# A change to a kernel

A Trainium2 kernel in Tile. Each change is traced through the code before it is run; then its result is given, and at the end why.

## The inputs

From the reference program:

~~~python
kernel_name = 'mk_prb_d1_jaxref_r8_bfec6f'
_drawn_inputs = setup_inputs
def setup_inputs(seed: int=0):
    np.random.seed(seed)
    _w = jnp.asarray
    def _L0_attn_setup():
        import jax, jax.numpy as jnp
        import numpy as np
        HEAD_NUM = 16
        NEG_BIG = 1000000.0
        key = jax.random.key(seed)
        ks = jax.random.split(key, 5)
        E = 128
        B, S = (1, 512)
        x = jax.random.normal(ks[0], (B, S, E), dtype=jnp.float32)
        W1 = jax.random.normal(ks[1], (E, 3 * E), dtype=jnp.float32) * (1.0 / np.sqrt(E))
        b1 = jax.random.normal(ks[2], (3 * E,), dtype=jnp.float32) * 0.02
        Wp = jax.random.normal(ks[3], (E, E), dtype=jnp.float32) * (1.0 / np.sqrt(E))
        bp = jax.random.normal(ks[4], (E,), dtype=jnp.float32) * 0.02
        return {'x': x, 'W1': W1, 'b1': b1, 'Wp': Wp, 'bp': bp}
    _L0_attn_in = _L0_attn_setup()
    def _L0_ffn_setup():
        import jax, jax.numpy as jnp
        import numpy as np
        TOP_K = 2
        def _ffn(x, gw, uw, dw):
            return jax.nn.silu(x @ gw.T) * (x @ uw.T) @ dw.T
        key = jax.random.key(seed)
        ks = jax.random.split(key, 8)
        w = lambda k, shape: jax.random.normal(k, shape, jnp.float32) * 0.02
        return dict(x=jax.random.normal(ks[0], (4, 256, 128), jnp.float32), gate_w=w(ks[1], (8, 128)), expert_gate=w(ks[2], (8, 352, 128)), expert_up=w(ks[3], (8, 352, 128)), expert_down=w(ks[4], (8, 128, 352)), shared_gate=w(ks[5], (352, 128)), shared_up=w(ks[6], (352, 128)), shared_down=w(ks[7], (128, 352)))
    _L0_ffn_in = _L0_ffn_setup()
    _d = {'L0_attn_x': _L0_attn_in['x'], 'L0_attn_W1': _L0_attn_in['W1'], 'L0_attn_b1': _L0_attn_in['b1'], 'L0_attn_Wp': _L0_attn_in['Wp'], 'L0_attn_bp': _L0_attn_in['bp'], 'L0_ffn_gate_w': _L0_ffn_in['gate_w'], 'L0_ffn_expert_gate': _L0_ffn_in['expert_gate'], 'L0_ffn_expert_up': _L0_ffn_in['expert_up'], 'L0_ffn_expert_down': _L0_ffn_in['expert_down'], 'L0_ffn_shared_gate': _L0_ffn_in['shared_gate'], 'L0_ffn_shared_up': _L0_ffn_in['shared_up'], 'L0_ffn_shared_down': _L0_ffn_in['shared_down']}
    _x0 = _d['L0_attn_x']
    _d['L0_attn_x'] = jax.random.normal(jax.random.fold_in(jax.random.key(seed), 1), (8, 512, 128), dtype=_x0.dtype)
    del _x0
    return _d
def setup_inputs(seed=0):
    import zlib
    import numpy as np
    out = dict(_drawn_inputs(seed))
    spreads = {}
    factors = {'L0_attn_b1': 17.328,
     'L0_attn_bp': 15.961,
     'L0_ffn_gate_w': 8.0,
     'L0_ffn_expert_gate': 8.0,
     'L0_ffn_expert_up': 8.0,
     'L0_ffn_expert_down': 8.0,
     'L0_ffn_shared_gate': 5.959,
     'L0_ffn_shared_up': 5.908,
     'L0_ffn_shared_down': 5.937}
    for name, (base, spread) in spreads.items():
        noise = np.random.default_rng([zlib.crc32(name.encode()), seed]).standard_normal(out[name].shape)
        drawn = base * np.exp(spread * noise) if base else spread * noise
        out[name] = jnp.asarray(drawn.astype(out[name].dtype))
    for name, factor in factors.items():
        out[name] = (out[name] * factor).astype(out[name].dtype)
    return out
~~~

## The kernel

This version passes the check below.

~~~python
from contextlib import ExitStack, nullcontext
from functools import partial
import concourse.bass as bass
import concourse.tile as tile
from concourse import mybir
from concourse.bass import ds, ts
from concourse.masks import make_identity
from concourse._compat import with_exitstack
F32 = mybir.dt.float32
I32 = mybir.dt.int32
BF16 = mybir.dt.bfloat16
F32R = mybir.dt.float32r
AF = mybir.ActivationFunctionType
ALU = mybir.AluOpType
AX = mybir.AxisListType
PSUM = bass.MemoryType.PSUM
PE = mybir.EngineType.PE
SP = mybir.EngineType.SP
DVE = mybir.EngineType.DVE
ACT = mybir.EngineType.Activation
DRAM = bass.MemoryType.DRAM
SYNC = mybir.DependencyInfo(mybir.DependencyClass.Sync, mybir.DependencyReason.DATA)
P = 128
B, S, E = 8, 512, 128
H, D = 16, 8
NC = S // P
NT = B * NC
NG = H // 4
HH = H // 2
HP = HH // 2
NU = 3
NV = 2
AHEAD = 9
NE = 8
FF = 352
NF = 3
FP = NF * P
TOPK = 2
NP = TOPK * NT * P
BLK = P
MB = 2
FIRST = 13
LAST = (13, 14, 15)
PAIR = MB * BLK
NB = (NP // BLK + NE - 1 + MB - 1) // MB * MB
PURE = NP // PAIR
MIXED = NB - PURE * MB
ROW = E + TOPK
PIECE = 8
FILL = 2
BUSY = 22
PLACES = TOPK * NT * P
EPS = 1e-5
MASKED = -1e30
WHOLE = 1.5 * 2.0**23
LEAST = -3e38
QK = 4 * D
SIDE = 64
HALF = 16
@with_exitstack
def attn_moe_kernel(
    ctx: ExitStack,
    tc: tile.TileContext,
    x: bass.AP,
    w1q: bass.AP,
    w1k: bass.AP,
    bq: bass.AP,
    bk: bass.AP,
    w1v: bass.AP,
    bv: bass.AP,
    wp: bass.AP,
    bp: bass.AP,
    gate_w: bass.AP,
    w_exp: bass.AP,
    out: bass.AP,
):
    nc = tc.nc
    const = ctx.enter_context(tc.tile_pool(name="const", bufs=1))
    ctx.enter_context(tc.manual_schedule(engines={PE, DVE, ACT, SP}))
    eps_sb = const.tile([P, 1], F32, name="eps_sb")
    nc.vector.memset(eps_sb, EPS)
    x_sb = const.tile([P, NT, E], F32, name="x_sb")
    w1q_sb = const.tile([E, P], F32, name="w1q_sb")
    w1k_sb = const.tile([E, P], F32, name="w1k_sb")
    bq_sb = const.tile([P, 1], F32, name="bq_sb")
    bk_sb = const.tile([P, 1], F32, name="bk_sb")
    w1v_sb = const.tile([E, H * D], F32, name="w1v_sb")
    bv_sb = const.tile([P, H, D], F32, name="bv_sb")
    gate_sb = const.tile([E, 32], F32, name="gate_sb")
    nc.vector.memset(gate_sb, 0.0)
    ws_sb = const.tile([P, 3 * FP], F32, name="ws_sb")
    wp_sb = const.tile([E, E], F32, name="wp_sb")
    bp_sb = const.tile([P, E], F32, name="bp_sb")
    def load_x(b):
        nc.sync.dma_start(x_sb[:, ts(b, NC), :], x[b].rearrange("(p c) e -> p c e", c=NC))
    root = const.tile([P, 1], F32, name="root")
    nc.scalar.activation(root, eps_sb, AF.Sqrt)
    load_x(0)
    nc.sync.dma_start(w1q_sb, w1q)
    nc.sync.dma_start(w1k_sb, w1k)
    nc.scalar.dma_start(gate_sb[:, :NE], gate_w)
    nc.scalar.dma_start(bq_sb, bq)
    nc.scalar.dma_start(bk_sb, bk)
    load_x(1)
    nc.scalar.dma_start(w1v_sb, w1v)
    nc.scalar.dma_start(bv_sb.rearrange("p h d -> p (h d)"), bv.to_broadcast([P, H * D]))
    nc.sync.dma_start(ws_sb, w_exp[NE])
    for b in range(2, B):
        load_x(b)
    ident = const.tile([P, P], F32, name="ident")
    make_identity(nc, ident)
    v_ext = []
    for i in range(NV):
        t = const.tile([P, NC, H, 32], F32, name=f"v_ext{i}")
        v_ext.append(t)
    qs = const.tile([P, NU, HP, S], F32R, name="qs")
    ks = const.tile([P, NU, HP, S], F32R, name="ks")
    fills = const.tile([3, P], F32, name="fills")
    nc.vector.memset(fills, 1.0)
    nc.vector.memset(fills[:1], 0.0)
    def constant_rows(t, rows):
        for at_ in (QK, SIDE + QK):
            flat = t[at_ : at_ + rows].rearrange("p u i (c s) -> p (u i c) s", s=P)
            nc.sync.dma_start(
                flat.bitcast(F32),
                fills[:rows].unsqueeze(1).to_broadcast([rows, NU * HP * NC, P]),
            )
    mask_q = const.tile([P, P], BF16, name="mask_q")
    nc.gpsimd.memset(mask_q, 0.0)
    nc.gpsimd.affine_select(
        out=mask_q, in_=mask_q, pattern=[[-1, P]], compare_op=ALU.is_ge, fill=MASKED,
        base=0, channel_multiplier=1,
    )
    eye_2 = const.tile([P, 2, P], BF16, name="eye_2")
    mask_q2 = const.tile([P, 2, P], BF16, name="mask_q2")
    mask_k2 = const.tile([P, 2, P], BF16, name="mask_k2")
    for m, sign, compare, fill in (
        (mask_q2, 1, ALU.is_ge, MASKED), (mask_k2, -1, ALU.is_ge, MASKED),
        (eye_2, 1, ALU.not_equal, 1.0),
    ):
        nc.gpsimd.memset(m, 0.0)
        for t in range(2):
            nc.gpsimd.affine_select(
                out=m[ts(t, SIDE)], in_=m[ts(t, SIDE)], pattern=[[sign * SIDE, 2], [-sign, P]],
                compare_op=compare, fill=fill, base=0, channel_multiplier=sign,
            )
    for t in v_ext:
        nc.gpsimd.memset(t, 0.0)
        for u in range(2):
            nc.gpsimd.memset(t[:, :, ts(u, HH), u * HALF + D : u * HALF + D + 1], 1.0)
    ones16 = const.tile([P, P], BF16, name="ones16")
    nc.gpsimd.memset(ones16, 1.0)
    before = const.tile([P, P], BF16, name="before")
    nc.gpsimd.memset(before, 0.0)
    nc.gpsimd.affine_select(
        out=before, in_=before, pattern=[[1, P]], compare_op=ALU.is_gt, fill=-1.0,
        base=0, channel_multiplier=-1,
    )
    count_i = const.tile([P, NB], I32, name="count_i")
    nc.gpsimd.iota(count_i, pattern=[[1, NB]], base=0, channel_multiplier=0)
    upto = const.tile([P, NE, NE], F32, name="upto")
    nc.gpsimd.memset(upto, 1.0)
    nc.gpsimd.affine_select(
        out=upto, in_=upto, pattern=[[1, NE], [-1, NE]], compare_op=ALU.is_ge, fill=0.0,
        base=0, channel_multiplier=0,
    )
    tops = const.tile([P, 2, 2, NC], F32, name="tops")
    nc.vector.memset(tops, LEAST)
    diag = const.tile([P, 2, 2, NC], F32, name="diag")
    xnT = const.tile([E, NT * P], F32, name="xnT")
    own_p = const.tile([P, 1], F32, name="own_p")
    nc.gpsimd.iota(
        own_p, pattern=[[0, 1]], base=0, channel_multiplier=1, allow_small_or_imprecise_dtypes=True
    )
    upto_p = const.tile([P, P], BF16, name="upto_p")
    nc.gpsimd.iota(
        upto_p, pattern=[[1, P]], base=0, channel_multiplier=0, allow_small_or_imprecise_dtypes=True
    )
    token = const.tile([P, NB], I32, name="token")
    goal = const.tile([P, NB], I32, name="goal")
    second = const.tile([P, 2, NB], F32, name="second")
    expert = const.tile([P, PURE + MIXED], I32, name="expert")
    dram1 = ctx.enter_context(tc.tile_pool(name="dram1", bufs=1, space=DRAM))
    table = dram1.tile([NT * P, ROW], F32, name="table")
    results = dram1.tile([PLACES, E], F32, name="results")
    def pool(name, bufs, **kw):
        return ctx.enter_context(tc.tile_pool(name=name, bufs=bufs, **kw))
    dram = pool("scratch", 2, space=DRAM)
    qk = pool("qk", 1)
    at = pool("at", 2)
    pr = pool("prob", 4)
    hid = pool("hid", 2)
    res = pool("res", 3)
    w_ps = pool("w_ps", 1, space=PSUM)
    m_ps = pool("m_ps", 1, space=PSUM)
    av_ps = pool("av_ps", 1, space=PSUM)
    mi_ps = pool("mi_ps", 3, space=PSUM)
    def misc(shape, name, dtype=F32):
        return mi_ps.tile(shape, dtype, tag="mi", name=name)
    a_sb, in_dram, parts_of = {}, {}, {}
    def in_order(v):
        return v.rearrange("e (p c) -> e c p", c=NC)
    ordered = {}
    def put_in_order(b, tiles):
        o = at.tile([E, S], F32, name="ordered")
        nc.scalar.copy(in_order(o), tiles.rearrange("e (c p) -> e c p", p=P))
        ordered[b] = o
    def project_qk(b, i):
        if i == 0:
            p_new = qk.tile([P, 2, 2, S], F32R, name="parts")
            parts_of[b] = p_new
        parts = parts_of[b]
        w, bias = ((w1q_sb, bq_sb), (w1k_sb, bk_sb))[i]
        ps = misc([P, S], "qk_ps")
        nc.tensor.matmul(ps, lhsT=w, rhs=ordered[b], start=True, stop=True)
        nc.scalar.activation(parts[:, i, 0, :], ps, AF.Identity, bias=bias)
        nc.vector.scalar_tensor_tensor(
            parts[:, i, 1, :], ps, bias, parts[:, i, 0, :].bitcast(F32), ALU.add, ALU.subtract
        )
        return partial(store_qk, b, i)
    def store_qk(b, i):
        parts = parts_of[b]
        name = "qk"[i]
        for half in range(2):
            to = dram.tile([2, SIDE, S], F32, name=f"d{name}{half}")
            nc.sync.dma_start(
                to.rearrange("r p s -> p r s"), parts[ts(half, SIDE), i].bitcast(F32)
            )
            in_dram.setdefault((b, half), []).append(to.rearrange("r (d h) s -> r d h s", h=HH))
    def project_v(b):
        ps = misc([P, NC, H, D], "v_ps")
        for c in range(NC):
            nc.tensor.matmul(
                ps[:, c].rearrange("p h d -> p (h d)"),
                lhsT=ordered[b][:, ts(c, P)], rhs=w1v_sb, start=True, stop=True,
            )
        for u in range(2):
            nc.vector.tensor_tensor(
                v_ext[b % NV][:, :, ts(u, HH), ds(u * HALF, D)], ps[:, :, ts(u, HH)],
                bv_sb[:, ts(u, HH)].unsqueeze(1).to_broadcast([P, NC, HH, D]), ALU.add,
            )
    def fetch(u):
        from_q, from_k = in_dram[divmod(u, 2)]
        for t in range(2):
            for a in range(2):
                at_ = SIDE * t + 2 * D * a
                nc.sync.dma_start(
                    ks[at_ : at_ + 2 * D, u % NU].bitcast(F32),
                    from_k[:, :, t::2].rearrange("r d h s -> (r d) h s"),
                )
                if a == 0:
                    nc.sync.dma_start(
                        qs[at_ : at_ + 2 * D, u % NU].bitcast(F32),
                        from_q[:, :, t::2].rearrange("r d h s -> (r d) h s"),
                    )
                else:
                    for r in range(2):
                        d = nc.sync.dma_start(
                            qs[at_ + D * r : at_ + D * r + D, u % NU].bitcast(F32),
                            from_q[1 - r, :, t::2],
                        )
        return d.ins
    def rows_of(n, jj, rows):
        u, i, t = n // 2 % NU, n % 2 * 2 + jj // 2, jj % 2
        at_ = slice(SIDE * t, SIDE * t + rows)
        return qs[at_, u, i, :], ks[at_, u, i, :]
    def mask_half(out_, t, k, mask):
        nc.tensor.matmul(
            out_, lhsT=eye_2[ts(t, SIDE), k], rhs=mask, start=False, stop=True,
            skip_group_check=True,
        )
    TILES = [("wide", 0), ("wide", 2), ("mixed", 0), ("mixed", 2), ("half", 0)]
    NTILES = len(TILES)
    def fill(n, kind, j, bare, spare):
        ps = m_ps.tile([P, 2, S], F32, name="sc") if spare else w_ps.tile([P, 2, S], F32, name="scT")
        def part(out_, jj, width, first):
            q, k = rows_of(n, jj, QK + 3)
            i = NC - width // P
            nc.tensor.matmul(
                out_, lhsT=k[:, ts(i, P)], rhs=q[:, i * P :], start=first, stop=True,
                skip_group_check=True,
            )
        if kind == "half":
            blocks = [(u * 2 * P, 2 * P) for u in range(2)]
        else:
            blocks = [(0, S)] if kind == "wide" else [(0, 3 * P), (3 * P, P)]
        for at_, width in blocks:
            for t in range(2):
                jj = (at_ // P if kind == "half" else j) + t
                part(ps[:, t, at_ : at_ + width], jj, width, at_ == 0)
        if not bare:
            for k in range(2):
                for at_, _ in blocks:
                    for t in range(2):
                        mask_half(ps[:, t, at_ : at_ + P], t, k, mask_k2[ts(t, SIDE), k])
        return ps
    MASKED_TILES = (0, 2)
    ahead = []
    def prepare(n, i):
        ps = m_ps.tile([P, 2, S], F32, name="sc")
        if i in MASKED_TILES:
            nc.scalar.copy(
                ps.rearrange("p t (b k) -> p (t b) k", k=P),
                mask_q.unsqueeze(1).to_broadcast([P, 2 * NC, P]),
            )
        ahead.append(ps)
    def peak_scores(n, i):
        ready_ = bool(ahead)
        ps = ahead.pop() if ready_ else m_ps.tile([P, 2, S], F32, name="sc")
        def part(at_, jj, c, key, count, start):
            q, k = rows_of(n, jj, QK + 1 if n else QK)
            nc.tensor.matmul(
                ps[:, jj % 2, ts(at_, P) if count == 1 else ds(at_ * P, count * P)],
                lhsT=q[:, ts(c, P)], rhs=k[:, key * P : (key + count) * P],
                start=start, stop=True, skip_group_check=True,
            )
        j = i // 2 * 2
        if i == 4:
            blocks = [(0, 0, 2, 0, 2, True), (2, 2, 2, 0, 2, False)]
        elif i in MASKED_TILES:
            blocks = [(c, j, c, c, 1, not ready_ and c == 0) for c in range(NC)]
        else:
            blocks = [(0, j, 3, 0, 3, True), (3, j, 1, 0, 1, False)]
        for at_, jj, *rest in blocks:
            for t in range(2):
                part(at_, jj + t, *rest)
        if i in MASKED_TILES and not ready_:
            for k in range(2):
                for t in range(2):
                    mask_half(
                        ps[:, t].rearrange("p (b k) -> p b k", k=P), t, k,
                        mask_q2[ts(t, SIDE), k].unsqueeze(1).to_broadcast([SIDE, NC, P]),
                    )
        return ps
    def maxima(n, i):
        ps = peak_scores(n, i)
        if i == 4:
            nc.vector.tensor_reduce(
                tops[:, :, :, 2],
                ps.rearrange("p t (u k) -> p t u k", u=2), AX.X, ALU.max,
            )
        elif i in MASKED_TILES:
            nc.vector.tensor_reduce(
                diag[:, :, i // 2, :], ps.rearrange("p t (b k) -> p t b k", k=P), AX.X, ALU.max
            )
        else:
            nc.vector.tensor_reduce(tops[:, :, i // 2, 3], ps[:, :, : 3 * P], AX.X, ALU.max)
            nc.vector.tensor_reduce(tops[:, :, i // 2, 1], ps[:, :, 3 * P :], AX.X, ALU.max)
    def shift_parts(n):
        top = at.tile([P, 2, 2 * NC], F32, name="row_max")
        nc.vector.tensor_tensor(
            top.rearrange("p t (i c) -> p t i c", c=NC), tops, diag, ALU.max
        )
        parts = at.tile([P, 2, 2, 2 * NC], F32R, name="m_parts")
        hi, lo = parts[:, :, 0], parts[:, :, 1]
        nc.vector.tensor_scalar_mul(hi, top, -1.0)
        nc.vector.scalar_tensor_tensor(lo, top, -1.0, hi.bitcast(F32), ALU.mult, ALU.subtract)
        return parts
    def shift(n, parts):
        ps = misc([32, P], "mT_ps")
        nc.tensor.transpose(
            ps, parts.rearrange("p t r m -> p (t r m)").bitcast(F32), ident
        )
        mT = at.tile([32, P], F32R, name="mT")
        nc.vector.tensor_copy(mT, ps)
        return partial(put_shift, n, mT)
    def put_shift(n, mT):
        for t in range(2):
            row = SIDE * t + QK + 1
            nc.sync.dma_start(
                qs[row : row + 2, n // 2 % NU, ts(n % 2, 2), :].rearrange(
                    "r i (c s) -> r (i c) s", s=P
                ).bitcast(F32),
                mT[ts(t, 16)].bitcast(F32),
            )
    masked = []
    def on_pool():
        return tc.issue_after(masked[-1]) if masked else nullcontext()
    def weigh(n, kind, j, by_pool, spare):
        ps = fill(n, kind, j, by_pool, spare)
        pT = pr.tile([P, 2, S], F32, name="pT")
        nc.scalar.activation(pT, ps, AF.Exp, scale=D**-0.5)
        if by_pool:
            if kind == "half":
                diagonals = [pT.rearrange("p t (u k) -> p (t u) k", u=2)[:, :, :P]]
            else:
                diagonals = [pT[:, :, :P]] + ([pT[:, :, 3 * P :]] if kind == "mixed" else [])
            for d in diagonals:
                m = nc.gpsimd.affine_select(
                    out=d, in_=d, pattern=[[0, d.shape[1]], [1, P]], compare_op=ALU.is_ge,
                    fill=0.0, base=0, channel_multiplier=-1,
                )
                masked.append(m.ins)
        return pT
    def attend(n, tiles, av):
        b, g = divmod(n, NG)
        def add(jj, c, weights):
            at_ = HH * (g % 2) + 4 * (g // 2) + jj
            nc.tensor.matmul(
                av[32 * jj : 32 * jj + 32, c * P :], lhsT=v_ext[b % NV][:, c, at_, :],
                rhs=weights, start=(c == 0 and g % 2 == 0), stop=(c == NC - 1 and g % 2 == 1),
                skip_group_check=True,
            )
        heads = [(j + t, pT[:, t]) for _, j, pT in reversed(tiles) for t in range(2)]
        kind = tiles[0][0]
        if kind == "wide":
            for jj, w in heads:
                add(jj, 0, w)
        elif kind == "mixed":
            for jj, w in heads:
                add(jj, 1, w[:, : 3 * P])
            for jj, w in heads:
                add(jj, 3, w[:, 3 * P :])
        else:
            for t, w in heads:
                for u in range(2):
                    add(2 * u + t, 2, w[:, ts(u, 2 * P)])
    group_sums = {}
    def evacuate(n, av):
        o_sb = at.tile([P, S], F32, name="o_sb")
        nc.scalar.copy(o_sb, av)
        group_sums[n] = o_sb
    def divide(n):
        b, g = divmod(n, NG)
        o_sb = group_sums.pop(n)
        ot = misc([P, NC, 4, 32], "ot")
        for c in range(NC):
            nc.tensor.transpose(ot[:, c].rearrange("p j s -> p (j s)"), o_sb[:, ts(c, P)], ident)
        rden = at.tile([P, NC, 4, 2, 1], F32, name="rden")
        sums = ot.rearrange("p c j (u s) -> p c j u s", u=2)
        nc.vector.reciprocal(
            rden.rearrange("p c j u o -> p (c j) u o"),
            sums.rearrange("p c j u s -> p (c j) u s")[:, :, :, D : D + 1],
        )
        if g == 1:
            a_new = at.tile([P, NC, E], F32, name="a_new")
            a_sb[b] = a_new
        for u in range(2):
            nc.vector.tensor_tensor(
                a_sb[b][:, :, ts(g - 1 + u, 4 * D)].rearrange("p c (j d) -> p c j d", d=D),
                sums[:, :, :, u, :D], rden[:, :, :, u].to_broadcast([P, NC, 4, D]), ALU.mult,
            )
    def turn(b):
        ps = misc([E, S], "aT_ps")
        for c in range(NC):
            nc.tensor.transpose(ps[:, ts(c, P)], a_sb[b][:, c, :], ident)
        nc.scalar.copy(xnT[:, ts(home(b), S)].rearrange("e (c p) -> e c p", p=P), in_order(ps))
    def home(b):
        return b % (LAST[0] * MB // NC)
    def offset(b):
        xb = x_sb[:, ts(b, NC), :]
        with on_pool():
            nc.gpsimd.tensor_tensor(xb, xb, bp_sb.unsqueeze(1).to_broadcast([P, NC, E]), ALU.add)
    def join(b):
        ps = misc([P, NC, E], "p_ps")
        for c in range(NC):
            nc.tensor.matmul(
                ps[:, c], lhsT=xnT[:, ts(home(b) * NC + c, P)], rhs=wp_sb, start=True, stop=True
            )
        xb = x_sb[:, ts(b, NC), :]
        nc.vector.tensor_tensor(xb, ps, xb, ALU.add)
    shared = [j for j in range(NT // MB) if j not in LAST] + list(LAST)
    stream = [("shared", j) for j in shared[:FIRST]]
    stream += [("routed", j) for j in range(NB // MB)]
    stream += [("shared", j) for j in shared[FIRST:]]
    weights, held, turned, hidden, scales = {}, {}, {}, {}, {}
    later_pools = {}
    def load_weights(k, c):
        if k >= len(stream) or stream[k][0] == "shared":
            return
        j = stream[k][1]
        if j < PURE and c:
            return
        j = j if j < PURE else PURE + MB * (j - PURE) + c
        e = nc.sync.value_load(expert[0:1, j : j + 1], min_val=0, max_val=NE - 1)
        w = later_pools["wexp"].tile([P, 3 * FP], F32, name="w")
        nc.sync.dma_start(w, w_exp[ds(e, 1)].rearrange("o p f -> p (o f)"))
        weights.setdefault(k, []).append(w)
    def load_slots(k):
        if k >= len(stream) or stream[k][0] == "shared":
            return
        j = stream[k][1]
        s = later_pools["inp"].tile([P, MB, ROW], F32, name="s")
        for c in range(MB):
            at_ = MB * j + c
            with on_pool():
                nc.gpsimd.indirect_dma_start(
                    s[:, c], None, table,
                    bass.IndirectOffsetOnAxis(ap=token[:, at_ : at_ + 1], axis=0),
                )
        held[k] = s
    def turn_slots(k):
        kind, j = stream[k]
        if kind == "shared":
            turned[k] = [ws_sb], xnT[:, ts(j, PAIR)]
            return
        s = held[k]
        ps = misc([E, PAIR], "s_ps")
        for c in range(MB):
            nc.tensor.transpose(ps[:, ts(c, P)], s[:, c, :E], ident)
        sT = later_pools["turned"].tile([E, PAIR], F32, name="sT")
        nc.scalar.copy(sT, ps)
        turned[k] = weights[k], sT
    def choose_weights(k):
        kind, j = stream[k]
        if kind == "shared":
            return
        w_own = later_pools["scales"].tile([P, MB, 2], F32, name="w_own")
        wide = second[:, :, ts(j, MB)].rearrange("p i c -> p c i")
        nc.vector.tensor_tensor(w_own, held[k][:, :, E:], wide, ALU.mult)
        scales[k] = later_pools["scales"].tile([P, MB, 1], F32, name="scale")
        nc.vector.tensor_tensor(scales[k], w_own[:, :, :1], w_own[:, :, 1:], ALU.add)
    def chunk(k, f):
        w, sT = turned[k]
        if f == 0:
            h_new = hid.tile([P, NF, PAIR], F32, name="h")
            hidden[k] = h_new
        h = hidden[k]
        gu = misc([P, 2, PAIR], "gu")
        for i in range(2):
            for c in range(len(w)):
                part = ts(c, PAIR // len(w))
                nc.tensor.matmul(
                    gu[:, i, part], lhsT=w[c][:, ds(i * FP + f * P, P)], rhs=sT[:, part],
                    start=True, stop=True,
                )
        th = res.tile([P, PAIR], F32, name="th")
        nc.scalar.activation(th, gu[:, 0], AF.Tanh, scale=0.5)
        nc.vector.scalar_tensor_tensor(th, th, 1.0, gu[:, 0], ALU.add, ALU.mult)
        nc.vector.tensor_tensor(h[:, f], gu[:, 1], th, ALU.mult)
    placed = []
    to_place = []
    def place_rows(at_, o):
        with on_pool():
            d = nc.gpsimd.indirect_dma_start(
                results, bass.IndirectOffsetOnAxis(ap=goal[:, at_ : at_ + 1], axis=0), o, None,
                bounds_check=PLACES - 1, oob_is_err=False,
            )
        if placed:
            tc.declare_no_dep(d.ins, group="places", reason="no two results share a place")
        tc.add_to_no_dep_group("places", d.ins)
        placed.append(d.ins)
    def down(k, c):
        kind, j = stream[k]
        w, _ = turned[k]
        h = hidden[k]
        y = misc([P, E], "y")
        for f in range(NF):
            nc.tensor.matmul(
                y, lhsT=h[:, f, ts(c, P)], rhs=w[c % len(w)][:, ds(2 * FP + f * P, P)],
                start=(f == 0), stop=(f == NF - 1),
            )
        if kind == "routed":
            at_ = MB * j + c
            o = res.tile([P, E], F32, name="o")
            nc.scalar.activation(o, y, AF.Identity, scale=scales[k][:, c])
            to_place.append(partial(place_rows, at_, o))
        else:
            xb = x_sb[:, j * MB + c, :]
            nc.vector.scalar_tensor_tensor(xb, y, 0.5, xb, ALU.mult, ALU.add)
        if c == MB - 1:
            del turned[k], hidden[k]
            held.pop(k, None)
            scales.pop(k, None)
    def experts():
        turn_slots(0)
        turn_slots(1)
        for k in range(len(stream)):
            load_slots(k + 3)
            yield partial(chunk, k, 0), [partial(down, k - 1, 0)] if k else []
            yield partial(chunk, k, 1), (
                [partial(down, k - 1, 1)] if k else []
            ) + [partial(choose_weights, k)]
            load_weights(k + 2, 0)
            yield partial(chunk, k, 2), [partial(turn_slots, k + 2)] if k + 2 < len(stream) else []
            load_weights(k + 2, 1)
        yield None, [partial(down, len(stream) - 1, c) for c in range(MB)]
    def gather(i, b):
        with on_pool():
            d = nc.gpsimd.dma_start(
                x_sb[:, ts(b, NC), :],
                results[ts(i * B + b, S)].rearrange("(p c) e -> p c e", c=NC),
                accum_op=ALU.add,
            )
        for o in placed:
            tc.add_manual_dep(d.ins, o.name, SYNC, reason="any block may hold these tokens")
    kept = LAST[0] * MB // NC
    to_gather = [(i, b) for i in range(TOPK) for b in range(kept)]
    to_gather += [(i, b) for i in range(TOPK) for b in range(kept, B)]
    beside = experts()
    aside = []
    late = []
    total_steps = B * NG * NTILES
    ready = {}
    behind_all = {}
    def due(step, f, to=None):
        (ready if to is None else to).setdefault(step, []).append(f)
    def look(t):
        n, i = divmod(t, NTILES)
        maxima(n, i)
        if i == NTILES - 1:
            return lambda: due(t - AHEAD + 1, partial(shift, n, shift_parts(n)))
        return lambda: None
    def side(step, most):
        for f in ready.pop(step, []):
            then(step, f())
        for _ in range(most):
            if aside:
                aside.pop(0)()
    def behind(step):
        for f in behind_all.pop(step, []):
            then(step, f())
    def then(step, more):
        if more is not None:
            due(step + 1, more)
    through = []
    def extra():
        do, more = next(beside, (None, []))
        if do is None and not more:
            through.append(True)
        if do is not None:
            do()
        aside.extend(more)
    early = ExitStack()
    hot_pool = early.enter_context(tc.tile_pool(name="hot", bufs=3))
    ro = early.enter_context(tc.tile_pool(name="router", bufs=1))
    ln = early.enter_context(tc.tile_pool(name="ln", bufs=2))
    rows = ro.tile([P, NT, ROW], F32, name="rows")
    count = ro.tile([P, PURE + 2 * MIXED], F32, name="count")
    count16 = ro.tile([P, NB], BF16, name="count16")
    nc.gpsimd.tensor_copy(count16, count_i)
    nc.gpsimd.tensor_copy(count[:, :PURE], count_i[:, : PURE * MB : MB])
    for i in range(2):
        nc.gpsimd.tensor_copy(count[:, ds(PURE + i * MIXED, MIXED)], count_i[:, PURE * MB :])
    logits = ro.tile([P, NT, NE], F32, name="logits")
    same_expert = ro.tile([P, NE, NT], BF16, name="same_expert")
    nc.gpsimd.memset(same_expert, 1.0)
    nc.gpsimd.memset(same_expert[:, :, :1], 0.0)
    same_tile = ro.tile([P, NT, NE], F32, name="same_tile")
    nc.gpsimd.memset(same_tile, 1.0)
    nc.gpsimd.memset(same_tile[:, :, :1], 0.0)
    full_at = ro.tile([P, NT * P // BLK], F32, name="full_at")
    nc.gpsimd.tensor_scalar_mul(full_at, count16[:, : NT * P // BLK], float(BLK))
    rstd = ro.tile([P, NT], F32, name="rstd")
    less = ro.tile([P, NT], F32, name="less")
    stats = ro.tile([P, NT, 6], F32, name="stats")
    var = ro.tile([P, NT], F32, name="var")
    mean = ro.tile([P, NT], F32, name="mean")
    def measure(t0, t1):
        for t in range(t0, t1):
            nc.vector.bn_stats(stats[:, t], x_sb[:, t, :])
    def scale(b0, b1):
        these = slice(b0 * NC, b1 * NC)
        n = (b1 - b0) * NC
        v, r, l, m = var[:, these], rstd[:, these], less[:, these], mean[:, these]
        st = stats[:, these]
        a = ln.tile([P, n], F32, name=f"a{n}")
        if b0 < 2:
            eng = nc.vector
            eng.tensor_tensor(a, st[:, :, 1], st[:, :, 4], ALU.subtract)
            eng.tensor_tensor(v, st[:, :, 2], st[:, :, 5], ALU.add)
            eng.scalar_tensor_tensor(a, a, 0.25, a, ALU.mult, ALU.mult)
            eng.scalar_tensor_tensor(v, v, 1.0 / E, a, ALU.mult, ALU.add)
            nc.scalar.activation(a, v, AF.Sqrt, bias=eps_sb)
            eng.tensor_tensor(m, st[:, :, 1], st[:, :, 4], ALU.add)
            eng.reciprocal(r, a)
            eng.scalar_tensor_tensor(l, m, -0.5, r, ALU.mult, ALU.mult)
            return
        eng = nc.gpsimd
        eng.tensor_tensor(a, st[:, :, 1], st[:, :, 4], ALU.subtract)
        eng.tensor_tensor(m, st[:, :, 1], st[:, :, 4], ALU.add)
        eng.tensor_tensor(v, st[:, :, 2], st[:, :, 5], ALU.add)
        eng.tensor_tensor(a, a, a, ALU.mult)
        eng.tensor_scalar(v, v, 1.0 / E, EPS, ALU.mult, ALU.add)
        eng.tensor_scalar_mul(a, a, 0.25)
        eng.tensor_tensor(v, v, a, ALU.add)
        eng.tensor_scalar(
            r.bitcast(I32), v.bitcast(I32), -0.5, float(0x5F3759DF), ALU.mult, ALU.add
        )
        for _ in range(3):
            eng.tensor_tensor(a, r, r, ALU.mult)
            eng.tensor_tensor(a, a, v, ALU.mult)
            eng.tensor_scalar(a, a, -0.5, 1.5, ALU.mult, ALU.add)
            eng.tensor_tensor(r, r, a, ALU.mult)
        eng.tensor_scalar_mul(m, m, -0.5)
        eng.tensor_tensor(l, m, r, ALU.mult)
    def norm(b):
        for c in range(NC):
            t = b * NC + c
            if c % 2:
                nc.scalar.activation(
                    rows[:, t, :E], x_sb[:, t, :], AF.Identity,
                    bias=less[:, t : t + 1], scale=rstd[:, t : t + 1],
                )
            elif b > 1:
                nc.gpsimd.tensor_scalar(
                    rows[:, t, :E], x_sb[:, t, :], rstd[:, t : t + 1], less[:, t : t + 1],
                    ALU.mult, ALU.add,
                )
            else:
                nc.vector.scalar_tensor_tensor(
                    rows[:, t, :E], x_sb[:, t, :], rstd[:, t : t + 1],
                    less[:, t : t + 1].to_broadcast([P, E]), ALU.mult, ALU.add,
                )
    def turn_rows(b):
        tp = misc([E, S], "tp")
        for c in range(NC):
            nc.tensor.transpose(tp[:, ts(c, P)], rows[:, b * NC + c, :E], ident)
        if b:
            nc.scalar.copy(xnT[:, ts(b, S)], tp)
        else:
            put_in_order(b, tp)
            nc.vector.tensor_copy(xnT[:, ts(b, S)], tp)
    def gates(b0):
        ps = misc([P, S], "lgT")
        for i in range(4):
            nc.tensor.matmul(
                ps[ts(i, 32)], lhsT=gate_sb, rhs=xnT[:, ts(b0 + i, S)], start=True, stop=True,
                skip_group_check=True,
            )
        lgT = at.tile([P, S], F32, tag="o_sb", name="lgT_sb")
        nc.scalar.copy(lgT, ps)
        return partial(turn_gates, b0, lgT)
    def turn_gates(b0, lgT):
        lg = misc([P, NC, 4, 32], "lg")
        for c in range(NC):
            nc.tensor.transpose(lg[:, c].rearrange("p i e -> p (i e)"), lgT[:, ts(c, P)], ident)
        nc.scalar.copy(
            logits[:, b0 * NC : (b0 + 4) * NC].rearrange("p (i c) e -> p c i e", c=NC),
            lg[:, :, :, :NE],
        )
    def spread(v):
        return v.unsqueeze(2).to_broadcast([P, NT, NE])
    def route():
        def flat(v):
            return v.rearrange("p a b -> p (a b)")
        lmax = ro.tile([P, NT], F32, name="lmax")
        nc.vector.tensor_reduce(lmax, logits, AX.X, ALU.max)
        prob = ro.tile([P, NT, NE], F32, name="prob")
        hots = ro.tile([P, TOPK, NT, NE], F32, name="hots")
        equal = ro.tile([P, NT, NE], F32, name="equal")
        nth = ro.tile([P, NT, NE], F32, name="nth")
        left, tops = logits, [lmax]
        for i in range(TOPK):
            if i:
                rest = ro.tile([P, NT, NE], F32, tag="rest", name="rest")
                nc.vector.scalar_tensor_tensor(
                    rest, hots[:, 0], MASKED, logits, ALU.mult, ALU.add
                )
                left = rest
                top = ro.tile([P, NT], F32, name=f"top{i}")
                nc.vector.tensor_reduce(top, left, AX.X, ALU.max)
                tops.append(top)
                yield
            nc.vector.tensor_tensor(equal, left, spread(tops[i]), ALU.is_equal)
            if not i:
                with on_pool():
                    nc.gpsimd.tensor_tensor(prob, logits, spread(lmax), ALU.subtract)
                yield
            nc.vector.tensor_tensor_scan(
                flat(nth), flat(same_tile), flat(equal), 0.0, ALU.mult, ALU.add
            )
            if i:
                yield
            nc.vector.scalar_tensor_tensor(
                hots[:, i], nth, 1.0, equal, ALU.is_equal, ALU.mult
            )
            if not i:
                yield
        nc.scalar.activation(prob, prob, AF.Exp)
        second_p = ro.tile([P, NT], F32, name="second_p")
        nc.vector.tensor_tensor(second_p, tops[1], lmax, ALU.subtract)
        both = ro.tile([P, NE, NT], BF16, name="both")
        nc.vector.tensor_tensor(
            both.rearrange("p e t -> p t e"), hots[:, 0], hots[:, 1], ALU.add
        )
        yield
        nc.scalar.activation(second_p, second_p, AF.Exp)
        run = ro.tile([P, NE, NT], BF16, name="run")
        nc.vector.tensor_tensor_scan(flat(run), flat(same_expert), flat(both), 0.0, ALU.mult, ALU.add)
        yield
        sums_ps = misc([P, NT + 1, NE], "place")
        place, total_ps = sums_ps[:, :NT], sums_ps[:, NT]
        nc.tensor.matmul(
            flat(place), lhsT=ones16, rhs=run.rearrange("p e t -> p t e"), start=True, stop=False
        )
        nc.tensor.matmul(
            flat(place), lhsT=before, rhs=both.rearrange("p e t -> p t e"), start=False, stop=True
        )
        nc.tensor.matmul(total_ps, lhsT=ones16, rhs=run[:, :, NT - 1], start=True, stop=True)
        psum = ro.tile([P, NT], F32, name="psum")
        nc.vector.tensor_reduce(psum, prob, AX.X, ALU.add)
        nc.vector.reciprocal(psum, psum)
        total = ro.tile([P, NE], F32, name="total")
        nc.vector.tensor_copy(total, total_ps)
        placed_in = ro.tile([P, NT, NE], F32, name="placed_in")
        nc.scalar.copy(placed_in, place)
        yield
        most = NT * P // BLK
        over = ro.tile([P, NE, most], F32, tag="rest", name="over")
        nc.vector.tensor_tensor(
            over, total.unsqueeze(2).to_broadcast([P, NE, most]),
            full_at.unsqueeze(1).to_broadcast([P, NE, most]), ALU.is_gt,
        )
        own = ro.tile([P, 2, NE], F32, name="own")
        blocks = ro.tile([P, 2, NE], F32, name="blocks")
        nc.vector.tensor_reduce(
            blocks.rearrange("p u e -> p e u"), over.rearrange("p e (m u) -> p e u m", u=MB),
            AX.X, ALU.add,
        )
        nc.vector.tensor_tensor(own[:, 1], blocks[:, 0], blocks[:, 1], ALU.subtract)
        nc.vector.tensor_scalar_mul(own[:, 0], blocks[:, 1], float(MB))
        sums = ro.tile([P, 2, NE, NE], F32, name="sums")
        nc.vector.tensor_tensor(
            sums, upto.unsqueeze(1).to_broadcast([P, 2, NE, NE]),
            own.unsqueeze(2).to_broadcast([P, 2, NE, NE]), ALU.mult,
        )
        yield
        ends = ro.tile([P, 2, NE], F32, name="ends")
        nc.vector.tensor_reduce(ends, sums, AX.X, ALU.add)
        alone_at = ro.tile([P, 1], F32, name="alone_at")
        nc.vector.tensor_scalar_max(alone_at, ends[:, 0, NE - 1 :], float(PURE * MB))
        nc.vector.tensor_scalar(ends[:, 1], ends[:, 1], alone_at, None, ALU.add)
        starts = ro.tile([P, 2, NE], F32, name="starts")
        nc.vector.tensor_tensor(starts, ends, own, ALU.subtract)
        apart = ro.tile([P, NE], F32, name="apart")
        paired = ro.tile([P, NE], F32, name="paired")
        where = ro.tile([P, NT, NE], F32, name="where")
        def every(v):
            return v.unsqueeze(1).to_broadcast([P, NT, NE])
        with on_pool():
            nc.gpsimd.tensor_scalar_mul(paired, own[:, 0], float(BLK))
            nc.gpsimd.tensor_tensor(apart, starts[:, 1], ends[:, 0], ALU.subtract)
            nc.gpsimd.tensor_tensor(where, placed_in, every(paired), ALU.subtract)
        yield
        nc.vector.scalar_tensor_tensor(where, where, 0.0, every(apart), ALU.is_ge, ALU.mult)
        with on_pool():
            nc.gpsimd.tensor_tensor(where, where, every(starts[:, 0]), ALU.add)
            nc.gpsimd.tensor_scalar_mul(where, where, float(BLK))
            nc.gpsimd.tensor_tensor(where, where, placed_in, ALU.add)
        yield
        yield
        for i in range(TOPK):
            nc.vector.tensor_tensor(hots[:, i], hots[:, i], where, ALU.mult)
        yield
        own_sum = ro.tile([P, TOPK, NT], F32, name="own_sum")
        nc.vector.tensor_reduce(own_sum, hots, AX.X, ALU.add)
        slot = ro.tile([P, TOPK * NT], I32, name="slot")
        nc.vector.tensor_copy(slot, flat(own_sum))
        yield
        pos_i = ro.tile([P, TOPK * NT], I32, name="pos_i")
        blk_i = ro.tile([P, TOPK * NT], I32, name="blk_i")
        nc.vector.tensor_scalar(pos_i, slot, BLK - 1, None, ALU.bitwise_and)
        nc.vector.tensor_scalar(blk_i, slot, 7, None, ALU.logical_shift_right)
        pos = ro.tile([P, TOPK * NT], F32, name="pos")
        blk = ro.tile([P, TOPK * NT], BF16, name="blk")
        nc.vector.tensor_copy(pos, pos_i)
        nc.vector.tensor_copy(blk, blk_i)
        yield
        nc.vector.tensor_tensor(second_p, second_p, psum, ALU.mult)
        wsum = ro.tile([P, NT], F32, name="wsum")
        nc.vector.scalar_tensor_tensor(wsum, psum, 1e-20, second_p, ALU.add, ALU.add)
        nc.vector.reciprocal(wsum, wsum)
        for i, p_ in enumerate((psum, second_p)):
            nc.vector.scalar_tensor_tensor(
                rows[:, :, E + i], p_, 0.5, wsum, ALU.mult, ALU.mult
            )
        to_table = table.rearrange("(b p c) e -> p b c e", p=P, c=NC)
        found = ro.tile([P, 2, NB], F32, name="found")
        nc.vector.memset(found, 0.0)
        pieces = TOPK * NT // PIECE
        whats, theres = {}, {}
        def compare(m):
            these = ts(m, PIECE)
            def over(v):
                return v[:, these].unsqueeze(2).to_broadcast([P, PIECE, NB])
            what = hot_pool.tile([P, 2, PIECE, NB], BF16, name="what")
            nc.vector.tensor_tensor(
                what[:, 0], count16.unsqueeze(1).to_broadcast([P, PIECE, NB]), over(blk),
                ALU.is_equal,
            )
            there = hot_pool.tile([P, PIECE, P], BF16, name="there")
            for t in range(PIECE):
                turn_ = m * PIECE + t
                nc.vector.tensor_scalar(
                    there[:, t], upto_p, pos[:, ds(turn_, 1)], float(turn_ + 1),
                    ALU.is_equal, ALU.mult,
                )
            whats[m], theres[m] = what, there
        def own(m):
            nc.scalar.activation(whats[m][:, 1], whats[m][:, 0], AF.Identity, scale=own_p)
        def gather_up(m):
            sums_of = misc([P, 2, NB], "sums_of")
            for t in range(PIECE):
                nc.tensor.matmul(
                    sums_of, lhsT=theres[m][:, t], rhs=whats[m][:, :, t], start=(t == 0),
                    stop=(t == PIECE - 1),
                )
            nc.vector.tensor_tensor(found, found, sums_of, ALU.add)
        listed = PURE + 2 * MIXED
        done = ro.tile([P, listed, NE], F32, name="done")
        def compare_ends():
            for i, these in enumerate((slice(0, listed - MIXED), slice(listed - MIXED, listed))):
                shape = [P, these.stop - these.start, NE]
                nc.vector.tensor_tensor(
                    done[:, these], count[:, these].unsqueeze(2).to_broadcast(shape),
                    ends[:, i].unsqueeze(1).to_broadcast(shape), ALU.is_ge,
                )
        def count_ends():
            which = ro.tile([P, listed], F32, name="which")
            nc.vector.tensor_reduce(which, done, AX.X, ALU.add)
            last = which[:, PURE : PURE + MIXED]
            nc.vector.tensor_tensor(last, last, which[:, PURE + MIXED :], ALU.add)
            past = ro.tile([P, MIXED], F32, name="past")
            nc.vector.tensor_scalar(
                past, count[:, PURE + MIXED :], alone_at, -float(NE), ALU.is_ge, ALU.mult
            )
            nc.vector.tensor_tensor(last, last, past, ALU.add)
            nc.vector.tensor_scalar_min(expert, which[:, : PURE + MIXED], float(NE - 1))
        experts_of = (compare_ends, count_ends)
        for m in range(pieces + 2):
            if m >= 2:
                gather_up(m - 2)
            if 1 <= m <= pieces:
                own(m - 1)
            if m < pieces:
                if m % 2 == 0:
                    two = PIECE // NC
                    nc.sync.dma_start(
                        to_table[:, ts(m // 2, two)],
                        rows[:, ts(m // 2, PIECE)].rearrange("p (b c) e -> p b c e", c=NC),
                    )
                compare(m)
            else:
                experts_of[m - pieces]()
            yield
        turn_, part = found[:, 0], found[:, 1]
        inverse = ro.tile([P, NB], F32, name="inverse")
        nc.vector.tensor_scalar_max(inverse, turn_, 1.0)
        nc.vector.reciprocal(inverse, inverse)
        nc.vector.tensor_tensor(part, part, inverse, ALU.mult)
        nc.vector.tensor_scalar(part, part, WHOLE, WHOLE, ALU.add, ALU.subtract)
        number = ro.tile([P, NB], F32, name="number")
        chunk_i = ro.tile([P, NB], I32, name="chunk_i")
        nc.vector.tensor_scalar_add(chunk_i, turn_, float(NC - 1))
        nc.vector.tensor_scalar(chunk_i, chunk_i, NC - 1, None, ALU.bitwise_and)
        chunk_of = ro.tile([P, NB], F32, name="chunk_of")
        nc.vector.tensor_copy(chunk_of, chunk_i)
        nc.vector.tensor_scalar_mul(part, part, float(NC))
        nc.vector.scalar_tensor_tensor(number, turn_, float(P), part, ALU.mult, ALU.add)
        nc.vector.scalar_tensor_tensor(number, chunk_of, 1.0 - P, number, ALU.mult, ALU.add)
        absent = ro.tile([P, NB], F32, name="absent")
        nc.vector.tensor_scalar(absent, turn_, 0.5, float(PLACES + S + P), ALU.is_lt, ALU.mult)
        nc.vector.scalar_tensor_tensor(goal, number, -float(P), absent, ALU.add, ALU.add)
        nc.vector.tensor_scalar(second[:, 1], turn_, NT + 0.5, None, ALU.is_gt)
        nc.vector.tensor_scalar(second[:, 0], second[:, 1], -1.0, 1.0, ALU.mult, ALU.add)
        nc.vector.scalar_tensor_tensor(
            number, second[:, 1], -float(NT * P), number, ALU.mult, ALU.add
        )
        nc.vector.tensor_scalar(token, number, -float(P), 0.0, ALU.add, ALU.max)
    routing = route()
    done_routing = []
    def some_routing():
        if not done_routing and next(routing, "end") == "end":
            done_routing.append(True)
            early.close()
            later_pools["wexp"] = pool("wexp", 3 * MB)
            later_pools["inp"] = pool("inp", 6)
            later_pools["turned"] = pool("turned", 3)
            later_pools["scales"] = pool("scales", 4)
    measure(0, NC)
    scale(0, 1)
    norm(0)
    turn_rows(0)
    then_q = project_qk(0, 0)
    then_k = project_qk(0, 1)
    then_q()
    then_k()
    fetch(0)
    constant_rows(ks, 3)
    constant_rows(qs, 1)
    measure(NC, 2 * NC)
    scale(1, 2)
    norm(1)
    measure(2 * NC, 4 * NC)
    scale(2, 4)
    project_v(0)
    extra()
    turn_rows(1)
    extra()
    side(-99, 2)
    measure(4 * NC, B * NC)
    scale(4, B)
    norm(2)
    norm(3)
    for b in range(2, 2 + FILL):
        extra()
        side(-99, 2)
        turn_rows(b)
    fetch(1)
    nc.sync.dma_start(wp_sb, wp)
    nc.sync.dma_start(bp_sb, bp.to_broadcast([P, E]))
    due(-AHEAD, partial(gates, 0))
    for at_, b in ((-AHEAD, 4), (2 - AHEAD, 6)):
        due(at_, partial(norm, b))
        due(at_ + 1, partial(turn_rows, b))
        due(at_ + 1, partial(norm, b + 1))
        due(at_ + 2, partial(turn_rows, b + 1))
    due(5 - AHEAD, partial(gates, 4))
    for b in range(1, B):
        at_ = 5 * NG * (b - 1)
        first = {1: 1, 2: 19}.get(b, at_ - 5)
        due(first - 1, partial(put_in_order, b, xnT[:, ts(b, S)]), behind_all)
        due(first, partial(project_qk, b, 0), behind_all)
        due(first + (1 if b < 3 else 2), partial(project_qk, b, 1), behind_all)
        due(at_ + (8 if b > 1 else 3), partial(project_v, b), behind_all)
    routed = -2
    alone = set(range(3, 21, 2))
    for t in range(AHEAD):
        parts_then = look(t)
        extra()
        parts_then()
        if t - AHEAD >= routed:
            some_routing()
        side(t - AHEAD, 2)
        behind(t - AHEAD)
    for n in range(B * NG):
        b, g = divmod(n, NG)
        waiting = []
        for i, (kind, j) in enumerate(TILES):
            step = n * NTILES + i
            if i == 1 and n % 2 == 1 and (n + 3) // 2 < 2 * B:
                fetch((n + 3) // 2)
            by_pool = step >= BUSY and len(placed) < NB
            spare = step >= total_steps - AHEAD + 1 and step % 2 == 1
            waiting.append((kind, j, weigh(n, kind, j, by_pool, spare)))
            while to_place:
                to_place.pop(0)()
            parts_then = look(step + AHEAD) if step + AHEAD < total_steps else lambda: None
            if step not in alone:
                extra()
            parts_then()
            if done_routing and step + AHEAD + 1 < total_steps:
                prepare(*divmod(step + AHEAD + 1, NTILES))
            if step >= routed:
                some_routing()
            side(step, 2)
            for f in late:
                f()
            behind(step)
            late = []
            if i == 1 and g % 2 == 0:
                av = av_ps.tile([P, S], F32, name="av")
            if i in (1, 3, 4):
                late = [partial(attend, n, waiting, av)]
                waiting = []
            if BUSY < step <= BUSY + B:
                offset(step - BUSY - 1)
            if len(placed) == NB:
                for _ in range(2):
                    if to_gather and (to_gather[0][1] < kept or through):
                        gather(*to_gather.pop(0))
        if g % 2 == 1:
            late.append(partial(evacuate, n, av))
            due(step + 3, partial(divide, n))
        if g == NG - 1:
            due(step + 4, partial(turn, b))
            due(step + 5, partial(join, b), behind_all)
    while to_gather:
        gather(*to_gather.pop(0))
    for f in late:
        f()
    for step in sorted(set(ready) | set(behind_all)):
        for f in ready.pop(step, []) + behind_all.pop(step, []):
            more = f()
            if more is not None:
                more()
    for b in range(B):
        nc.sync.dma_start(out[b].rearrange("(p c) e -> p c e", c=NC), x_sb[:, ts(b, NC), :])
_OUT = (B, S, E)
def _lay_out(inp):
    import numpy as np
    a = {k: np.asarray(v) for k, v in inp.items()}
    w1 = a["L0_attn_W1"].reshape(E, H, 3 * D)
    b1 = a["L0_attn_b1"].reshape(H, 3 * D)
    def by_dim(v):
        halves = v.reshape(*v.shape[:-2], 2, HH, D)
        return np.swapaxes(halves, -1, -2).reshape(*v.shape[:-2], D * H)
    def experts(name):
        return np.concatenate([a[f"L0_ffn_expert_{name}"], a[f"L0_ffn_shared_{name}"][None]], axis=0)
    def by_parity(v):
        return v.reshape(-1, NG // 2, 2, 4 * D).swapaxes(1, 2).reshape(-1, H * D)
    pad = ((0, 0), (0, 0), (0, FP - FF))
    w_gate = np.pad(experts("gate").transpose(0, 2, 1), pad)
    w_up = np.pad(experts("up").transpose(0, 2, 1), pad)
    w_down = np.pad(experts("down"), pad)
    w_down = w_down.reshape(NE + 1, E, NF, P).transpose(0, 3, 2, 1).reshape(NE + 1, P, FP)
    arrays = {
        "x": a["L0_attn_x"],
        "w1q": by_dim(w1[:, :, :D]),
        "w1k": by_dim(w1[:, :, D : 2 * D]),
        "bq": by_dim(b1[:, :D]).reshape(P, 1),
        "bk": by_dim(b1[:, D : 2 * D]).reshape(P, 1),
        "w1v": by_parity(w1[:, :, 2 * D :]),
        "bv": by_parity(b1[:, 2 * D :]),
        "wp": a["L0_attn_Wp"],
        "bp": a["L0_attn_bp"].reshape(1, E),
        "gate_w": a["L0_ffn_gate_w"].T,
        "w_exp": np.concatenate([w_gate, w_up, w_down], axis=2),
    }
    return {f"in_{k}_dram": np.ascontiguousarray(v) for k, v in arrays.items()}
def kernel(**inputs):
    import concourse.bacc as bacc
    from concourse.bass_utils import run_bass_kernel_spmd
    nc = bacc.Bacc("TRN2", target_bir_lowering=False, num_devices=1)
    arrays = _lay_out(inputs)
    args = [
        nc.dram_tensor(k, v.shape, mybir.dt.from_np(v.dtype), kind="ExternalInput").ap()
        for k, v in arrays.items()
    ]
    args.append(nc.dram_tensor("out_0_dram", _OUT, F32, kind="ExternalOutput").ap())
    with tile.TileContext(nc) as tc:
        attn_moe_kernel(tc, *args)
    r = run_bass_kernel_spmd(nc, [arrays], core_ids=[0])
    return r.results[0]["out_0_dram"]
~~~

## The check

Each version is built for the chip and then run in the instruction-level simulator with its race detector on. The run must end, and the outputs must be finite and agree with the reference within bounds. A version can fail by a data race, a semaphore race, a deadlock, NaN or inf, wrong values, a read of memory that it has not written, or a refusal by the build. The simulator fills memory that was never written with NaN and refuses most reads of bytes that still belong to an earlier tile. Tile gives a tile its slot at its first write; tiles of one tag take their slots in the order in which the code first writes them, while other ready work may be reordered; a deadlock over slots is found when the kernel is built. The race detector takes semaphore waits and drains, with what follows from them, as order. Queue order serves between TensorE's matmuls and transposes, except in the row-tile case below; on another engine it does not order a compute instruction's write after an earlier compute instruction's read, whatever the distance. It also counts as data races, when nothing orders them, two engines on one PSUM bank and 32-partition quadrant, reads included; two matmuls from different row tiles of one tiling mode into one bank and quadrant; and two Pool instructions in which different Q7 cores both read or both write the same 16 partitions, the cores being counted from each operand's start partition. A wait on an engine's compute instruction covers its earlier compute instructions. Most reads of SBUF or PSUM bytes last written under another tensor's name are refused, padding included.

## Change 1, to the kernel above

~~~diff
--- before.py
+++ after.py
@@ -30,7 +30,7 @@
 HP = HH // 2
 NU = 3
 NV = 2
-AHEAD = 9
+AHEAD = 7
 NE = 8
 FF = 352
 NF = 3
~~~

### Trace

1. One hunk: `AHEAD = 9` becomes 7. It enters `for t in range(AHEAD)`, `due(t - AHEAD + 1, partial(shift, ...))`, `look(step + AHEAD)`, `prepare`, `spare`, and the start-up keys `due(-AHEAD, gates 0)`, `due(at_, norm)`, `due(5 - AHEAD, gates 4)`. Buffers touched through order: `qs` shift rows, `tops`, `diag`, `ahead`, `xnT`, `logits`. No shape or tag size changes. `routed = -2` stays a literal.

2. Do the shift rows still arrive before the exponentials? `look` at t = 5n+4 runs at step 5n+4-7 = 5n-3 and queues `shift` for 5n-2. `side(5n-2)` runs it and `then` queues `put_shift` for 5n-1. `weigh(n, ...)` starts at step 5n. For n=0: t=4 is step -3, `shift` at -2, `put_shift` at -1, the last warm trip. For n=1: t=9 is step 2, then 3 and 4, and `weigh` is at 5. For n=31: t=159 is step 152, then 153 and 154, and `weigh` is at 155. `put_shift` is traced one step before its reader, and Tile makes the read wait on the DMA.

3. Do the peak scores read units that are not yet fetched? Fetches keep fixed steps: `fetch(2)` at step 6 (n=1, i=1), while unit 2 begins at t=20, now step 13 instead of 11. Looks only move later. Slot reuse modulo `NU = 3`: `fetch(u)` at step 5n+1 replaces groups n-3 and n-2, whose `weigh` ended at step 5(n-2)+4. That part is unharmed.

4. Start-up keys with 7: the warm loop covers steps -7 to -1. `gates(0)` and `norm(4)` at -7; `turn_gates(0)`, `turn_rows(4)`, `norm(5)` at -6; `turn_rows(5)`, `norm(6)` at -5; `turn_rows(6)`, `norm(7)` at -4; `turn_rows(7)` at -3; `gates(4)` at -2. `gates(4)` reads `xnT` of batches 4 to 7, all written by -3. Its return, `turn_gates(4)`, goes through `then` to step -1.

5. Is `logits` complete when routing begins? The warm loop has `if t - AHEAD >= routed: some_routing()` ahead of `side(t - AHEAD, 2)`. With 7 the first call is at t=5, step -2. `route` runs to its first `yield`: `nc.vector.tensor_reduce(lmax, logits, AX.X, ALU.max)`, then `equal`, then the Pool subtraction into `prob`. All read the whole `[P, 32, 8]` tile.

6. Writers of `logits`: only `turn_gates`, with `logits[:, b0 * NC : (b0 + 4) * NC]`. At step -6 it wrote tiles 0 to 15. Tiles 16 to 31 are written by `turn_gates(4)` in `side(-1)`, one trip after the reduction is traced. With 9, the keys were -4 for `gates(4)` and -3 for `turn_gates(4)`, one step ahead of -2; with 7 they are two steps later relative to the same literal.

7. Could the scheduler put the write first? Tile follows traced order, so the later copy is a write after a read and must wait for the reduction. `manual_schedule` also names DVE and ACT. No memset of `logits` exists, and its `ro` pool has one slot per name, first written at step -6. The 16 × 8 fp32 values per partition, 512 bytes, are unwritten at the read on every schedule.

8. Consequence beyond the read: those bytes hold NaN, so `lmax` for tiles 16 to 31 is NaN, as are `prob` and `second_p`, and hence the weights in `rows`. The value fault follows the unwritten read.

9. Do the expert trips still finish? Calls: 4 before the warm loop, 7 in it, 160 - 9 = 151 later, total 162. The stream has 16 + 36 = 52 entries, 3 × 52 + 1 = 157 yields, so call 158 sets `through`. The first `load_slots` of a routed entry is at k=10, call 31, later than before while routing keeps its steps. No deadlock arises here.

10. Forecast: the shift rows are tight but in order. The fault is certain: the first routing piece at step -2 reads the second half of `logits` before its only writer. The simulator should meet it as a read of never-written memory; an on-the-way NaN is the same event's other possible label. No earlier data race or build limit turned up.

Verdict before the run: it reads memory that it has not written, or goes out of bounds (chance of passing: 3 in 100).

### Result

The version read memory that it had not written, or went out of bounds.

~~~text
RuntimeError: Attempt to read data for sbuf tensor logits_212 (id: 45) accessed memory that's partially uninitialized
~~~

## Trying a fix

Steps 5 and 6 found this fault: the partially uninitialized `logits_212` is `logits`, half written when `lmax` reads it. The literal `routed = -2` stayed while `AHEAD` fell to 7. One repair is to start routing after step -1's `turn_gates`, so that `routed` follows `AHEAD`.

~~~diff
--- before.py
+++ after.py
@@ -1015,5 +1015,5 @@
         due(first + (1 if b < 3 else 2), partial(project_qk, b, 1), behind_all)
         due(at_ + (8 if b > 1 else 3), partial(project_v, b), behind_all)
-    routed = -2
+    routed = 7 - AHEAD
     alone = set(range(3, 21, 2))
     for t in range(AHEAD):
~~~

Routing now begins at step 0, after `turn_gates(4)` in `side(-1)`. The new risk is a late end: its 25 calls finish at step 24, when `later_pools` is filled. The first routed `load_slots` is expert call 31, now at step 28, so four steps remain, as before. The first prepared peak tile is still t=32. Call 158 falls at step 155, inside the loop. Remaining risk is an unseen ordering limit from the shorter lead. Chance of passing: 88 in 100.

The patched version passed the check.

The run confirms that with `routed = 7 - AHEAD`, zero here, routing starts after `logits` is complete; it was not run on a chip. The patch cures the fault and keeps `AHEAD = 7`. It gives up a start of routing inside the warm loop: `later_pools` and `prepare` begin two steps later. The try's figure for the first prepared peak tile is off by one: `done_routing` is set in step 24 after the test before `prepare`, so `prepare` first runs in step 25, with t=33; before the change it was step 23, also with t=33. Moving the start-up keys of `norm`, `turn_rows` and `gates` earlier is another place to mend, untested; no key may fall below `-AHEAD`, the first step that the warm loop visits.

## Why change 1 failed

The deciding rules: most reads of bytes that nothing has written yet are refused, a VectorE reduction's like this one included, and Tile, following the traced order, makes a write on another engine that is traced later, like this ScalarE copy, wait for the read. The reduction into `lmax` is the likely reader, since the message names no instruction.

Before the change, the keys computed from `AHEAD` put `turn_gates(4)` one step ahead of the fixed `routed`; nothing else tied the two together.

A chip would be harmed too: by the code, the reduction consumes whatever bytes lie there, and half the tokens are routed from them (not run).

The trace in hindsight. The forecast was right, by the true cause. Steps 5 and 6 decided it. Step 9's counts hold when recounted: 4 + 7 + 151 = 162 `extra` calls against 157 yields, and call 31 for k=10. Step 8's NaN chain through `lmax` was not run: the refused read ends the simulation first, which also settles step 10's doubt between an unwritten read and a NaN. The shift-row timing of step 2 is borne out by the patched version, which keeps `AHEAD = 7` and passes.

To carry over. When a look-ahead constant is changed, list the start-up keys that are computed from it and compare each with the literals that are not, such as a fixed step at which a consumer begins. Check that every part that the consumer reads is written first, counting the extra step that a returned continuation takes.
